# A change to a kernel

A Trainium2 kernel in raw Bass. Each change is traced through the code before it is run; then its result is given, and at the end why.

## The inputs

From the reference program:

~~~python
kernel_name = 'mk_vit_tower_d2_tok_img256_r4_e4b103'
~~~

The reference program's inputs, by name, type and shape:

~~~text
x: float32 [4, 3, 224, 224]
L0_tok_ln1_g: float32 [192]
L0_tok_ln1_b: float32 [192]
L0_tok_W1: float32 [192, 64]
L0_tok_b1: float32 [64]
L0_tok_ln2_g: float32 [64]
L0_tok_ln2_b: float32 [64]
L0_tok_Wp1: float32 [64, 64]
L0_tok_bp1: float32 [64]
L0_tok_lnp_g: float32 [64]
L0_tok_lnp_b: float32 [64]
L0_tok_Wp2: float32 [64, 64]
L0_tok_bp2: float32 [64]
L0_attn_wq: float32 [64, 64]
L0_attn_wk: float32 [64, 64]
L0_attn_wv: float32 [64, 64]
L0_attn_wa: float32 [64, 128]
L0_attn_wg: float32 [64, 64]
L0_attn_wo: float32 [64, 64]
L0_attn_gn_weight: float32 [64]
L0_attn_gn_bias: float32 [64]
L0_attn_bias: float32 [64]
L0_ffn_sW1: float32 [64, 64]
L0_ffn_sb1: float32 [64]
L0_ffn_sW2: float32 [64, 128]
L0_ffn_sb2: float32 [128]
L0_ffn_sW3: float32 [128, 64]
L0_ffn_sb3: float32 [64]
L0_ffn_eW1: float32 [4, 64, 128]
L0_ffn_eb1: float32 [4, 128]
L0_ffn_eW2: float32 [4, 128, 64]
L0_ffn_eb2: float32 [4, 64]
L0_ffn_eW3: float32 [4, 64, 64]
L0_ffn_eb3: float32 [4, 64]
L0_ffn_gW: float32 [64, 4]
L0_ffn_gb: float32 [4]
L1_attn_Q: float32 [8, 32, 64]
L1_attn_K: float32 [8, 32, 64]
L1_attn_VO: float32 [8, 64, 64]
L1_ffn_router_w: float32 [8, 64]
L1_ffn_w1: float32 [8, 64, 64]
L1_ffn_b1: float32 [8, 64]
L1_ffn_w2: float32 [8, 64, 64]
L1_ffn_b2: float32 [8, 64]
~~~

## The kernel

This version passes the check below. Parts that the changes do not touch are left out, as marked.

~~~python
from contextlib import ExitStack
import numpy as np
import concourse.bass as bass
from concourse import mybir
from concourse.alu_op_type import AluOpType as ALU
F32 = mybir.dt.float32
F32R = mybir.dt.float32r
ACT = mybir.ActivationFunctionType
AX = mybir.AxisListType
B, C, IMG, PS = 4, 3, 224, 8
NP = IMG // PS
TOK = NP * NP
HALF = TOK // 2
HCOL = NP // 2
D = 64
FEAT = C * PS * PS
KF = FEAT // 2
REP = 3
EPS = 1e-5
T = 112
NT = TOK // T
REST = HALF % T
OROWS = D + REST
HEADS, R = 8, 32
HG = 4
NH = B * HEADS
LEAD = 14
HEAD_HALVES = 2 * NT
RING = 3
E0, E1 = 4, 8
PAIRS = E1 // 2
GT = 98
NGT = HALF // GT
# ... lines 34 to 39 stand in the diff
        self.n, self.reg = start, 0
    def one(self):
        self.n += 1
        return 1
# ... lines 44 to 48 left out
    before = {t: t.n for t in per}
# ... lines 50 to 57 left out
TABLE_A = [("ident", 128), ("w1_t", FEAT), ("c64", D), ("ln1_g", 2), ("ln1_b", 2), ("b1", 1),
           ("wp1_t", 128), ("wp2_t", 128), ("wo_t", 128), ("wp2", 128),
           ("wg", 128), ("wo", 128), ("sw1", 128), ("ew1", E0 * 128), ("ew2", E0 * D),
           ("ew3", E0 // 2 * D), ("sw2", 2 * 128), ("sw3", D), ("gw", R), ("eb3", 128),
# ... lines 62 to 69 left out
    at, out = 0, {}
# ... lines 71 to 77 left out
def build(nc, x, table_a, table_b, out):
    ctx = ExitStack()
    with ctx:
        def sem(name):
            return ctx.enter_context(nc.semaphore(name))
        def sb(stack, name, shape, dt=F32):
            return stack.enter_context(nc.sbuf_tensor(name, shape, dt))
        wb = sb(ctx, "wb", [128, WIDTH_B])
        H = sb(ctx, "H", [128, B, HALF])
        xhat = sb(ctx, "xhat", [128, B, HALF])
        eps = sb(ctx, "eps", [128, 1])
# ... lines 89 to 95 stand in the diff
        mT = sb(ctx, "mT", [2 * NT, T], F32R)
        reg1 = ExitStack()
        state = sb(reg1, "state", [128, B, HALF])
        act = sb(reg1, "act", [128, B, HALF])
# ... lines 100 to 129 left out
        QKH = sb(reg1, "QKH", [128, 2, B * 2, TOK], F32R)
        QKL = sb(reg1, "QKL", [128, 2, B * 2, TOK], F32R)
        reg2 = ExitStack()
        wa = sb(reg2, "wa", [128, WIDTH_A])
        XF = sb(reg2, "XF", [D, B, TOK])
        sq = sb(reg2, "sq", [128, B, HALF])
# ... lines 136 to 151 stand in the diff
        sqm = sb(reg1, "sqm", [128, B, HALF])
        rsm = sb(reg1, "rsm", [128, HALF])
        wT1 = sb(reg1, "wT1", [96, B, HALF], F32R)
        mb2r = sb(reg1, "mb2r", [96, 2, 128], F32R)
# ... lines 156 to 162 left out
        P = ctx.enter_context(nc.psum_tensor("P", [128, 8, 512], F32))
        def bank(n, w=HALF):
            return P[:, n, 0:w]
        def A(name, rows=128):
            lo, hi = COLS_A[name]
            return wa[0:rows, lo:hi]
        def Bt(name, rows=128):
            lo, hi = COLS_B[name]
            return wb[0:rows, lo:hi]
        def col(name, n=0, rows=128):
# ... lines 173 to 179 left out
        pixels_in, wa_in, wb_in = sem("pixels_in"), sem("wa_in"), sem("wb_in")
        xf_in = [sem(f"xf_in{b}") for b in range(B)]
        vec_step, act_step = sem("vec_step"), sem("act_step")
        pair_full, pair_done, turned_full, turned_done = sem("pair_full"), sem("pair_done"), sem("turned_full"), sem("turned_done")
        gate_full, gate_used, base_ready = sem("gate_full"), sem("gate_used"), sem("base_ready")
        out_full, out_done = sem("out_full"), sem("out_done")
        w1_full, w1_ready, wp1_full, wp1_ready = sem("w1_full"), sem("w1_ready"), sem("wp1_full"), sem("wp1_ready")
        eps_set, woy_ready, sel0_ready, sel1_ready = sem("eps_set"), sem("woy_ready"), sem("sel0_ready"), sem("sel1_ready")
        stats_ready, sd_ready, xn_ready = sem("stats_ready"), sem("sd_ready"), sem("xn_ready")
        turned, xT_ready, patch_full, t0_done = sem("turned"), sem("xT_ready"), sem("patch_full"), sem("t0_done")
        vo_full, vb_ready = sem("vo_full"), sem("vb_ready")
        bias_in, bias_full, rows0_cleared = sem("bias_in"), sem("bias_full"), sem("rows0_cleared")
        means_set, copied, rstd_full = sem("means_set"), sem("copied"), sem("rstd_full")
        centred, squared, var_full, rstd_ready, normed = (sem("centred"), sem("squared"), sem("var_full"),
                                                          sem("rstd_ready"), sem("normed"))
        main_full, silu_ready, h0_ready = sem("main_full"), sem("silu_ready"), sem("h0_ready")
        h_ready = sem("h_ready")
        rows_cleared, logits_read = sem("rows_cleared"), sem("logits_read")
        logits_out, logits_turned = sem("logits_out"), sem("logits_turned")
        logits_full, expo_in, expo_out, gates_ready = (sem("logits_full"), sem("expo_in"), sem("expo_out"),
                                                       sem("gates_ready"))
        hid_full, hid_done = sem("hid_full"), sem("hid_done")
        wbc_full, wbc_done, moe_full = sem("wbc_full"), sem("wbc_done"), sem("moe_full")
        qk_full, qk_hi, qk_lo = sem("qk_full"), sem("qk_hi"), sem("qk_lo")
        qk_raw, pool_hi, qk_split = sem("qk_raw"), sem("pool_hi"), sem("qk_split")
# ... lines 205 to 210 stand in the diff
        st_full, exp_done, av_done, ctx_done = sem("st_full"), sem("exp_done"), sem("av_done"), sem("ctx_done")
        proj_full, proj_done = sem("proj_full"), sem("proj_done")
        added, summed, join_full = sem("added"), sem("summed"), sem("join_full")
        stored = [sem(f"stored{b}") for b in range(B)]
        block = ctx.enter_context(nc.Block())
# ... lines 216 to 218 left out
        XV_BANK = 7
# ... lines 220 to 225 left out
        MAX_BANKS, SCORE_BANK, OUT_BANK = (0, 1, 2, 6), 3, 7
        CTX_AT = 2
        CTX_BANK = SCORE_BANK + CTX_AT
        MAX_ROWS, FIRST_ROWS = (MAX_BANKS[3], 0), (XV_BANK, 0)
        OUT_AT = (3, 5)
        EARLY, LAST = range(B - 1), B - 1
# ... lines 232 to 276 left out
        def score_bank(j):
            return SCORE_BANK + j % RING
# ... lines 279 to 304 left out
        rows = out.rearrange("b (k i h j cd) d -> b i k h j (cd d)", k=REP, i=NP, h=2, j=OJ)
        BY_ACT = {(1, 1): range(REP), (2, 1): range(1), (B - 1, 1): range(REP)}
        def store(queue, b, j, copies):
            queue.wait_ge(out_done, 2 * b + 2)
            for k in copies:
                queue.dma_start(rows[b, :, k, :, j, :], OT[j * NP:(j + 1) * NP, b, :, :]).then_inc(stored[b], 16)
        @block.sync
        def _(sync):
# ... lines 313 to 316 left out
            sync.dma_start(wa[:, EARLY_A:WIDTH_A], table_a[:, EARLY_A:WIDTH_A]).then_inc(wb_in, 16)
            sync.dma_start(wb[:, :], table_b).then_inc(wb_in, 16)
            def features_in(b):
                sync.wait_ge(normed, 4 * ATT + b + 1)
# ... lines 321 to 326 stand in the diff
                    sync.wait_ge(qk_lo, queries)
                for dst, src in ((Qs[0:R, s, :], QKH[rows, 0, i, :]), (Qs[R:2 * R, s, :], QKH[rows, 0, i, :]),
                                 (Qs[2 * R:3 * R, s, :], QKL[rows, 0, i, :])):
# ... lines 330 to 341 stand in the diff
                    sync.dma_start(Qs[96 + r:97 + r, s, :].bitcast(F32), mT[r * NT:(r + 1) * NT, :].bitcast(F32)).then_inc(mrow_in[s], 16)
            features_in(0)
            fill_stacks(0, 0, queries=2, keys=4)
            fill_stacks(0, 1)
# ... lines 346 to 349 left out
            sync.wait_ge(xv_done, 1)
            sync.wait_ge(vb_ready, 1)
            fill_values(0, 0, 0)
            rows_to_stack(0, 0)
# ... lines 354 to 359 stand in the diff
                    fill_stacks(i + 1, s)
# ... lines 361 to 366 stand in the diff
                heads(2 * b + 1, b + 1, 0)
            sync.wait_ge(qk_split, 4)
            repeat(sync, 0, B - 1, {}, image)
            heads(2 * B - 2, B - 1, 1)
# ... lines 371 to 380 left out
        def _(scalar):
# ... lines 382 to 417 left out
            def rstd(dst, variance, small):
                nc.scalar.activation(dst, variance, ACT.Ln, bias=small).then_inc(act_step, steps.one())
                scalar.wait_ge(act_step, steps.now())
                nc.scalar.activation(dst, dst, ACT.Exp, scale=-0.5).then_inc(rstd_ready, 1)
            def norm(S):
                if S != TOK2:
                    nc.scalar.preload_act_table_set(LN_EXP)
                for b in range(B):
# ... lines 426 to 428 left out
                    rows = state[:, b, :] if S == TOK2 else xhat[:, b, :] if S == MOE0 else rows_bank(S, b)
# ... lines 430 to 460 left out
            for b in range(B + 1):
# ... lines 462 to 482 left out
                if b == 2:
                    nc.scalar.preload_act_table_set(LN_EXP)
                    scalar.wait_ge(var_full, ATT + 1)
                    rstd(rs[0:R, :], P[0:R, 4, 0:HALF], eps[0:R, :])
            def project_high(n):
                q, g = QK_ORDER[n]
                for h in range(2):
                    scalar.wait_ge(qk_full, 2 * n + h + 1)
                    nc.scalar.activation(QKH[:, q, g, h * HALF:(h + 1) * HALF], bank(FIRST_RING[n % 2][h]), ACT.Copy)\
                      .then_inc(qk_hi, 1)
            def project_raw(b, n):
                q, g = QK_ORDER[n]
                m = RAW.index((b, n))
                for h in range(2):
                    scalar.wait_ge(qk_full, 8 * b + 2 * n + h + 1)
                    nc.scalar.activation(QKL[:, q, 2 * b + g, h * HALF:(h + 1) * HALF].bitcast(F32),
                                         bank(raw_banks(m)[h]), ACT.Copy).then_inc(qk_raw, 1)
# ... lines 500 to 507 stand in the diff
                scalar.wait_ge(centred, 4 * (ATT - GATE) + b + 1)
                nc.scalar.activation(sq[:, b, :], bank(3 + b), ACT.Square).then_inc(squared, 1)
            scalar.wait_ge(var_full, ATT + 2)
            rstd(rs[:, :], bank(7), eps[:, :])
# ... lines 512 to 514 left out
            def max_rows(i, s, place):
                n, at = place
                scalar.wait_ge(turn_full, 4 * i + s + 1)
                nc.scalar.activation(mT[:, :], P[0:2 * NT, n, at:at + T], ACT.Copy).then_inc(turn_done, 1)
            for j in range(LEAD):
                if j == 8:
                    max_rows(0, 0, FIRST_ROWS)
                for kind, *at in BETWEEN.get(j, ()):
                    if kind == "qk":
                        project_raw(*at)
                    else:
# ... lines 526 to 533 stand in the diff
                if not first:
                    scalar.wait_ge(proj_full, n)
                nc.scalar.activation(CT[:, :], bank(CTX_BANK), ACT.Copy).then_inc(ctx_done, 1)
            def half_distance(k):
                n = slice(0, NROWS) if k == 0 else slice(NROWS, None)
                scalar.wait_ge(expo_in, 4 + k)
                nc.scalar.activation(gate1.e21[:, n], gate1.d21[:, n], ACT.Tanh, scale=-0.5).then_inc(expo_out, 1)
            def four_heads(i, first=False, final=False):
                for s in range(4):
# ... lines 543 to 546 left out
                    for u in range(NT):
# ... lines 548 to 563 left out
            def gelu(m):
                scalar.wait_ge(pair_full, m + 1)
                n = hidden_pair(m)
                nc.scalar.activation(g1[:, m // PAIRS, m % PAIRS, :, :], P[:, n:n + 2, 0:HALF], ACT.Gelu,
                                     bias=Bt("mb1")[:, m % PAIRS:m % PAIRS + 1]).then_inc(pair_done, 1)
# ... lines 569 to 576 left out
            def rows_out_of(b, part):
                c0, c1 = OUT_PARTS[part]
                scalar.wait_ge(out_full, 2 * b + part + 1)
                nc.scalar.activation(OT[:, b, :, :].rearrange("p h (c d) -> p h c d", d=D)[:, :, c0:c1, :],
                                     P[0:OJ * NP, block_bank(b, part), 0:(c1 - c0) * 128].rearrange("p (c h d) -> p h c d", h=2, d=D),
                                     ACT.Copy).then_inc(out_done, 1)
# ... lines 583 to 591 left out
        def _(pool):
            pool.wait_ge(t0_done, GROUPS)
            nc.gpsimd.memset(gate0.wsp[:, :, :].bitcast(F32), 0.0).then_inc(rows0_cleared, 1)
            for m, (b, n) in enumerate(RAW):
                for q, g in (QK_ORDER[n],):
                    for h in range(2):
                        k = 2 * m + h
                        cols = (slice(None), q, 2 * b + g, slice(h * HALF, (h + 1) * HALF))
                        pool.wait_ge(qk_raw, k + 1)
                        nc.gpsimd.tensor_copy(QKH[cols], QKL[cols].bitcast(F32)).then_inc(pool_hi, 1)
                        pool.wait_ge(pool_hi, k + 1)
                        nc.gpsimd.tensor_tensor(QKL[cols], QKL[cols].bitcast(F32), QKH[cols].bitcast(F32), ALU.subtract)\
                          .then_inc(qk_split, 1)
            def add_head(b, h):
                pool.wait_ge(proj_done, HEADS * b + h + 1)
                if h == 0:
                    nc.gpsimd.tensor_copy(OUT[:, b, :], part[:, 0, :]).then_inc(added, 1)
# ... lines 609 to 619 stand in the diff
            for b in EARLY:
                base(b)
            add_head(B - 1, HEADS - 2)
            base(LAST)
        @block.tensor
        def _(pe):
            def mm(dst, lhsT, rhs, start=True, stop=True, **more):
                return nc.tensor.matmul(dst, lhsT, rhs, start=start, stop=stop, **more)
# ... lines 628 to 634 left out
            def turn(g, p):
                pe.wait_ge(xn_ready, g + 1)
                for q in range(4):
                    for k in range(2):
                        last = mm(P[0:KF, 2 * p + k, q * T:(q + 1) * T], xn[:, p, q, k * KF:(k + 1) * KF], A("ident", T)[:, 0:T])
# ... lines 640 to 661 left out
            def norm(S, source=None, count=None, meanwhile=None):
                if source is not None:
                    for b in range(B):
                        pe.wait_ge(source, count(b))
                        mm(bank(b), Bt("center"), H[:, b, :]).then_inc(centred, 1)
# ... lines 667 to 674 left out
                for b in range(B):
                    if S != TOK2:
                        pe.wait_ge(copied, B * (S - POOL3) + b + 1)
                    rows = slice(b * R, (b + 1) * R)
                    mm(rstd_bank(S, b), spread[rows, :], rstd_buf(S)[rows, :]).then_inc(rstd_full, 1)
            pe.wait_ge(wb_in, 32)
            def centred_weights():
# ... lines 682 to 686 left out
                mm(P[:, 2, 128:256], A("wo_t"), Bt("center")).then_inc(wp1_full, 1)
# ... lines 688 to 701 left out
            for b in range(B):
                pe.wait_ge(normed, 4 * TOK2 + b + 1)
                mm(bank(b), wp1g[:, :], xhat[:, b, :]).then_inc(main_full, 1)
# ... lines 705 to 737 left out
                    last = nc.tensor.transpose(P[0:GT, 4, ct * 128:(ct + 1) * 128], gate.lt[:, ct * GT:(ct + 1) * GT], Bt("ident"))
# ... lines 739 to 756 left out
            def shared_first(b):
                mm(bank(bank_of(("s1", b), 0)), A("sw1"), xhat[:, b, :]).then_inc(hid_full, 1)
            def first_layer(b, amid=None):
                for e in range(E0):
                    if e == ROWS_AT and amid is not None:
                        amid()
                    for h in range(2):
                        n, rows = bank_of(("l1", b, e, h), 0), slice(h * D, (h + 1) * D)
                        mm(bank(n), ew1[rows, e, :], xhat[rows, b, :]).then_inc(hid_full, 1)
# ... lines 766 to 776 left out
            def broadcast_gate(sel, rows, n):
                if n >= 2:
                    pe.wait_ge(wbc_done, n - 1)
                mm(bank(WBC_BANKS[n % 2]), sel, rows).then_inc(wbc_full, 1)
            qk = A("qk").rearrange("p (q g h n) -> p q g h n", q=2, g=2, h=2)
            def project_pair(b, n):
                q, g = QK_ORDER[n]
                for h in range(2):
# ... lines 785 to 795 left out
                    rows = slice(h * D, (h + 1) * D)
                    mm(bank(banks[h]), qk[rows, q, g, h, :], xhat[rows, b, :]).then_inc(qk_full, 1)
            def centre(b):
# ... lines 799 to 801 left out
                mm(bank(max(4, 3 + b)), Bt("center"), H[:, b, :]).then_inc(centred, 1)
# ... lines 803 to 809 left out
            def spread_rstd(images, ready):
                pe.wait_ge(rstd_ready, ready)
                for b in images:
                    pe.wait_ge(copied, B * (ATT - POOL3) + b + 1)
                    rows = slice(b * R, (b + 1) * R)
                    mm(bank(max(4, 3 + b)), spread[rows, :], rs[rows, :]).then_inc(rstd_full, 1)
# ... lines 816 to 824 left out
            for b in range(B):
                second_layer(b, 1)
                pe.wait_ge(hid_done, HID["s1", b] + 1)
                for h in range(2):
                    rows = slice(h * D, (h + 1) * D)
                    mm(bank(bank_of(("s2", b, h), 0)), sw2[rows, h, :], s1[rows, :]).then_inc(hid_full, 1)
# ... lines 831 to 846 left out
                for part in range(2):
                    mm(bank(7), eb3r[:, part, :], wT0[:, :], part == 0, False, skip_group_check=True)
                for h in range(2):
                    mm(P[h * D:(h + 1) * D, 7, 0:HALF], A("sw3"), s2[:, h, :], False, False, skip_group_check=True)
# ... lines 851 to 855 left out
                for m in range(E0):
# ... lines 857 to 860 left out
                    last = mm(P[h * D:(h + 1) * D, 7, 0:HALF], ew3[:, m // 2, :], h2[:, m // 2, h, :], False,
                              m // 2 == E0 // 2 - 1, skip_group_check=True)
                last.then_inc(moe_full, 1)
            centre(2)
            centre(3)
            variances(range(B), 7)
            for n in range(2, 4):
# ... lines 868 to 886 stand in the diff
                    pe.wait_ge(slot_in[s], 96 * (i + 1))
                if back is not None:
                    pe.wait_ge(max_done, half - back + 1)
                mm(P[0:T, bank_, 0:HALF], Qs[0:96, s, t * T:(t + 1) * T], Ks[0:96, s, c * HALF:(c + 1) * HALF]).then_inc(max_full, 1)
            def max_turn(i, s, place):
                n, at = place
                pe.wait_ge(mhl_ready, 4 * i + s + 1)
                nc.tensor.transpose(P[0:2 * NT, n, at:at + T], mhl[:, :].bitcast(F32), Bt("ident", T)[:, 0:T]).then_inc(turn_full, 1)
            def score_half(i, s, u, c, first):
                k = HEAD_HALVES * (4 * i + s) + 2 * u + c
                j = 2 * u + c
                if u == 0 and c == 0:
                    pe.wait_ge(mrow_in[s], 32 * (i + 1))
                if j == CTX_AT and not (first and s == 0):
# ... lines 901 to 919 stand in the diff
                    pe.wait_ge(ctx_done, n + 1)
                    if not first:
                        pe.wait_ge(proj_done, n)
                    for k in range(2):
# ... lines 924 to 931 left out
            def join(b, n):
                if b in EARLY:
                    pe.wait_ge(max_done, HEAD_HALVES * NH)
# ... lines 935 to 937 left out
                for k in range(HALF // T):
                    for h in range(2):
                        mm(P[h * D:(h + 1) * D, n, k * T:(k + 1) * T], OUT[0:T, b, (2 * k + h) * D:(2 * k + h + 1) * D],
                           Bt("ident", T)[:, 0:T])
                for h in range(2):
                    own = slice(h * D, h * D + REST)
                    last = mm(P[h * D:(h + 1) * D, n, HALF - REST:HALF], OUT[own, b, (NT - 1) * D:NT * D], Bt("ident")[own, own])
                last.then_inc(join_full, 1)
            def centre_rows(b, n):
                pe.wait_ge(h_ready, 2 * B + b + 1)
                mm(bank(n), Bt("center"), H[:, b, :]).then_inc(centred, 1)
# ... lines 949 to 955 left out
            def spread_rows(images, n):
                pe.wait_ge(rstd_ready, FIRST_ROUND + (LAST in images))
                for b in images:
                    rows = slice(0, R) if b == LAST else slice(b * R, (b + 1) * R)
                    mm(bank(n + b % B if b != LAST else n), spread[rows, :], rsm[rows, :]).then_inc(rstd_full, 1)
# ... lines 961 to 966 left out
            def turn_router(images, n):
                rows = len(images) * R
# ... lines 969 to 973 left out
            def four_heads(i, first=False, final=False):
                for s in range(4):
                    ahead, more = (i + (s >= 2), (s + 2) % 4), not (final and s >= 2)
                    for u in range(NT):
                        if final and s == 2 and u in (0, 2, 4):
                            join(u // 2, u // 2)
                        if final and s == 3:
                            if u == 0:
                                spread_rows(EARLY, 0)
                            elif u == 2:
                                router(EARLY, 0)
                            elif u == 4:
# ... lines 986 to 995 left out
                                max_half(*ahead, u, c, max_bank(j), last_max(j))
                            score_half(i, s, u, c, first)
                    if final and s == 2:
                        for b in EARLY:
# ... lines 1000 to 1009 stand in the diff
                if j == 8:
                    pe.wait_ge(xv_done, 2)
                    max_turn(0, 0, FIRST_ROWS)
                for c in range(2):
                    max_half(0, j // 7, j % 7, c, (2 * j + c + 1) % RING, RING if j > 1 or (j, c) == (1, 1) else None)
# ... lines 1015 to 1019 left out
            pe.wait_ge(xv_done, B)
# ... lines 1021 to 1024 left out
            mw1 = Bt("mw1").rearrange("p (e n) -> p e n", e=PAIRS)
            mw2 = Bt("mw2").rearrange("p (e n) -> p e n", e=PAIRS)
            def hidden_layer(m):
                if m == 0:
                    pe.wait_ge(logits_read, 1)
                if m == 1:
                    pe.wait_ge(exp_done, HEAD_HALVES * NH)
# ... lines 1032 to 1035 left out
                for h in range(2):
                    rows = slice(h * D, (h + 1) * D)
# ... lines 1038 to 1076 left out
            pe.wait_ge(ctx_done, NH)
# ... lines 1078 to 1125 left out
        def _(vector):
            steps = Tally()
            def own():
# ... lines 1129 to 1133 left out
            nc.vector.memset(Ks[96:98, :, :].bitcast(F32), 1.0).then_inc(ones_set, 1)
# ... lines 1135 to 1175 left out
            def norm(S, between=None):
                for b in squared_by_vector(S):
                    wait_centred(vector, S, b)
                    nc.vector.tensor_tensor(square_buf(S)[:, b, :], state[:, b, :], state[:, b, :], ALU.mult).then_inc(squared, 1)
# ... lines 1180 to 1194 left out
                for b in range(B):
# ... lines 1196 to 1198 left out
                    nc.vector.tensor_tensor((act if S == GATE else xhat)[:, b, :], (state if S == TOK2 else xhat)[:, b, :],
                                            rstd_bank(S, b), ALU.mult).then_inc(normed, 1)
            def weights():
# ... lines 1202 to 1208 left out
                nc.vector.tensor_scalar(ycol[:, :], col("gn_w"), 0.0, col("gn_b"), ALU.mult, ALU.add).then_inc(vec_step, steps.one())
                own()
                nc.vector.tensor_tensor(biasc[:, 0:1], biasc[:, 0:1], P[:, 0, 0:1], ALU.add).then_inc(wp1_ready, 1)
                nc.vector.tensor_scalar(woy[:, :], A("wo"), ycol[:, :], None, ALU.mult)
                nc.vector.tensor_scalar(woyc[:, :], P[:, 2, 128:256], ycol[:, :], None, ALU.mult).then_inc(woy_ready, 1)
            def later_operands():
                vector.wait_ge(vo_full, 1)
                for h in range(2):
                    part_ = slice(h * D, (h + 1) * D)
                    at = h * (D + 1)
                    nc.vector.tensor_copy(VB[part_, :, at:at + D], P[part_, 5, 0:HEADS * D].rearrange("p (e d) -> p e d", d=D))
                    last = nc.vector.tensor_copy(VB[part_, :, at + D], wa[part_, COLS_A["e63"][0]:COLS_A["e63"][1]].broadcast_to([D, HEADS]))
# ... lines 1221 to 1223 left out
                split_weights(eb3r[:, 0, :], eb3r[:, 1, :], A("eb3", 96)).then_inc(sel0_ready, 1)
            vector.wait_ge(wb_in, 32)
            own()
            nc.vector.tensor_copy(means[:, 0:2], Bt("mean")[:, 0:128:D]).then_inc(vec_step, steps.one())
# ... lines 1228 to 1233 stand in the diff
            def tokenizer_out():
                for b in range(B):
                    vector.wait_ge(main_full, B + b + 1)
                    nc.vector.tensor_scalar(H[:, b, :], main_bank(GATE, b), col("bp2"), None, ALU.add).then_inc(h0_ready, 1)
            def gate_out():
                vector.wait_ge(h0_ready, B)
                for b in range(B):
                    vector.wait_ge(main_full, 3 * B + b + 1)
                    nc.vector.scalar_tensor_tensor(H[:, b, :], main_bank(MOE0, b), col("abias"), H[:, b, :], ALU.add, ALU.add)\
# ... lines 1243 to 1245 left out
            def tt(o, a, b_, op):
                nc.vector.tensor_tensor(o, a, b_, op).then_inc(vec_step, steps.one())
                own()
            def reduce(o, a, op):
                nc.vector.tensor_reduce(o, a, AX.X, op).then_inc(vec_step, steps.one())
                own()
# ... lines 1252 to 1254 left out
            def gating():
                N, E = B * NGT * 2, E0
# ... lines 1257 to 1263 left out
                nc.vector.tensor_tensor(gate.dif, gate.a[:, :, :], over(gate.m), ALU.subtract).then_inc(expo_in, 1)
                vector.wait_ge(expo_in, 1)
                nc.vector.scalar_tensor_tensor(gate.s1[:, :, :], gate.dif, 0.0, idx, ALU.is_equal, ALU.mult)                  .then_inc(vec_step, steps.one())
# ... lines 1267 to 1269 left out
                nc.vector.scalar_tensor_tensor(gate.p[:, :, :], gate.s1[:, :, :], -1e30, gate.dif, ALU.mult, ALU.add)                  .then_inc(vec_step, steps.one())
                own()
                nc.vector.tensor_reduce(gate.d21, gate.p[:, :, :], AX.X, ALU.max).then_inc(expo_in, 1)
# ... lines 1273 to 1279 left out
                nc.vector.scalar_tensor_tensor(gate.d21, gate.e21, -1.0, gate.v1[:, :], ALU.add, ALU.mult).then_inc(expo_in, 1)
# ... lines 1281 to 1284 left out
                nc.vector.tensor_scalar(gate.v1[:, :], gate.e21, 0.5, 0.5, ALU.mult, ALU.add).then_inc(vec_step, steps.one())
                nc.vector.tensor_scalar(gate.v2[:, :], gate.e21, -0.5, 0.5, ALU.mult, ALU.add).then_inc(vec_step, steps.one())
# ... lines 1287 to 1295 left out
                nc.vector.tensor_tensor(lo, w, hi.bitcast(F32), ALU.subtract).then_inc(gates_ready, 1)
            copy_logits(gate0, 1)
            gating()
            def times_gate(n, buf):
                vector.wait_ge(wbc_full, n + 1)
                nc.vector.tensor_tensor(buf, bank(WBC_BANKS[n % 2]), buf, ALU.mult).then_inc(wbc_done, 1)
            for b in range(B):
# ... lines 1303 to 1307 left out
                if b == 0:
                    vector.wait_ge(centred, 4 * (ATT - GATE) + 1)
                    nc.vector.tensor_copy(xhat[:, 0, :], bank(4)).then_inc(copied, 1)
                    vector.wait_ge(copied, B * (ATT - POOL3) + 1)
                    nc.vector.tensor_tensor(sq[:, 0, :], xhat[:, 0, :], xhat[:, 0, :], ALU.mult).then_inc(squared, 1)
                elif b == 1:
                    vector.wait_ge(rstd_full, B * ATT + 1)
                    nc.vector.tensor_tensor(xhat[:, 0, :], xhat[:, 0, :], bank(4), ALU.mult).then_inc(normed, 1)
# ... lines 1316 to 1321 left out
            for b in range(1, B):
                vector.wait_ge(squared, B * ATT + b + 1)
                nc.vector.tensor_copy(xhat[:, b, :], bank(3 + b)).then_inc(copied, 1)
            for b in range(1, B):
                vector.wait_ge(rstd_full, B * ATT + b + 1)
                nc.vector.tensor_tensor(xhat[:, b, :], xhat[:, b, :], bank(3 + b), ALU.mult).then_inc(normed, 1)
            def row_max(i, s, t, c, n):
                vector.wait_ge(max_full, HEAD_HALVES * (4 * i + s) + 2 * t + c + 1)
                nc.vector.tensor_reduce(mx[:, s % 2, c, t:t + 1], bank(n)[0:T, :], AX.X, ALU.max)\
                  .then_inc(max_done, 1)
            def minus_max(i, s, turns):
# ... lines 1333 to 1337 left out
                nc.vector.tensor_scalar(mhl[:, 0:NT], mxf[:, :], -1.0, None, ALU.mult).then_inc(vec_step, steps.one())
                own()
                nc.vector.scalar_tensor_tensor(mhl[:, NT:2 * NT], mxf[:, :], -1.0, mhl[:, 0:NT].bitcast(F32),
                                               ALU.mult, ALU.subtract).then_inc(mhl_ready, 1)
            def divide(i, s, first=False):
# ... lines 1343 to 1350 left out
                nc.vector.tensor_tensor(part[:, s % 3, :].rearrange("p (t d) -> p t d", d=D), got[:, :, 0:D],
                                        zi[:, :].unsqueeze(2).broadcast_to([OROWS, NT, D]), ALU.mult).then_inc(proj_done, 1)
# ... lines 1353 to 1373 left out
            def operands():
                nc.vector.tensor_copy(sel1r[:, :, :, :], Bt("sel1", 96).rearrange("p (e h n) -> p e h n", e=PAIRS, h=2))\
                  .then_inc(sel1_ready, 1)
                split_weights(mb2r[:, 0, :], mb2r[:, 1, :], Bt("mb2", 96)).then_inc(sel1_ready, 1)
            def join_rows(b, n):
                vector.wait_ge(join_full, b + 1)
                nc.vector.tensor_tensor(H[:, b, :], bank(n), H[:, b, :], ALU.add).then_inc(h_ready, 1)
            def centred_rows(b, n):
# ... lines 1382 to 1385 left out
                nc.vector.tensor_copy(xhat[:, b, :], bank(n)).then_inc(copied, 1)
                if b == LAST:
                    vector.wait_ge(copied, B * (MOE1 - POOL3) + b + 1)
                    nc.vector.tensor_tensor(sqm[:, b, :], xhat[:, b, :], xhat[:, b, :], ALU.mult).then_inc(squared, 1)
            def normalised(b, n):
                vector.wait_ge(copied, B * (MOE1 - POOL3) + b + 1)
                vector.wait_ge(rstd_full, B * MOE1 + b + 1)
                nc.vector.tensor_tensor(xhat[:, b, :], xhat[:, b, :], bank(n), ALU.mult).then_inc(normed, 1)
            def copy_router(images, n):
                rows = len(images) * R
                vector.wait_ge(logits_full, 2 + (LAST in images))
                nc.vector.tensor_copy(gate1.lt[0:rows, :], P[0:rows, n, 0:HALF]).then_inc(logits_out, 1)
# ... lines 1398 to 1406 left out
            def route(images, bank_, stage):
                k, E = int(LAST in images), E1
                n = slice(NROWS, None) if k else slice(0, NROWS)
                N = len(images) * NGT * 2
# ... lines 1411 to 1415 left out
                if stage == 0:
# ... lines 1417 to 1422 left out
                    nc.vector.scalar_tensor_tensor(s1, p, 0.0, idx, ALU.is_equal, ALU.mult).then_inc(vec_step, steps.one())
# ... lines 1424 to 1426 left out
                if stage == 1:
                    nc.vector.scalar_tensor_tensor(p, s1, -1e30, p, ALU.mult, ALU.add).then_inc(vec_step, steps.one())
# ... lines 1429 to 1487 left out
class Gate:
    def __init__(self, tile, E):
        N = B * NGT * 2
# ... lines 1491 to 1498 left out
def kernel(**inputs):
# ... lines 1500 to 1539 left out
    def gate_biases(v):
        E = v.shape[0]
# ... lines 1542 to 1583 left out
~~~

## The check

Each version is built for the chip and then run in the instruction-level simulator with its race detector on. The run must end, and the outputs must be finite and agree with the reference within bounds. A version can fail by a data race, a semaphore race, a deadlock, NaN or inf, wrong values, a read of memory that it has not written, or a refusal by the build. The simulator fills memory that was never written with NaN and refuses most reads of bytes that still belong to an earlier tile.

## Change 1, to the kernel above

~~~diff
--- before.py
+++ after.py
@@ -34,6 +34,10 @@
 NQ = 2 * NGT
 HROWS = 98
 OJ, OC = 2, HCOL // 2
+KT = 128
+NK = TOK // KT
+LEFT = TOK - NK * KT
+COPIES = KT // LEFT
 GROUPS = 7
 class Tally:
     def __init__(self, start=0):
@@ -89,7 +93,8 @@
         means = sb(ctx, "means", [128, R])
         spread = sb(ctx, "spread", [128, 128])
         VB = sb(ctx, "VB", [128, HEADS, 2 * D + 2])
-        XV = sb(ctx, "XV", [T, B, NT, D])
+        XV = sb(ctx, "XV", [KT, B, NK, D])
+        masks = sb(ctx, "masks", [KT, 4])
         mx = sb(ctx, "mx", [T, 2, 2, NT])
         mxf = sb(ctx, "mxf", [T, NT])
         mhl = sb(ctx, "mhl", [T, 2 * NT], F32R)
@@ -136,16 +141,24 @@
         rs = sb(reg2, "rs", [128, HALF])
         reg2.close()
         reg2 = ExitStack()
-        XVs = sb(reg2, "XVs", [T, 4, NT * D])
+        XVs = sb(reg2, "XVs", [KT, 4, NK * D])
         VBs = sb(reg2, "VBs", [128, 4, 2 * D + 2])
-        PT = sb(reg2, "PT", [T, NT, TOK])
+        PT = sb(reg2, "PT", [KT, NK, TOK])
+        E = sb(reg2, "E", [KT, HALF])
+        Z = sb(reg2, "Z", [KT, HALF], F32R)
+        VLs = sb(reg2, "VLs", [KT, 4, 2 * D], F32R)
         CT = sb(reg2, "CT", [128, HALF])
         zi = sb(reg2, "zi", [OROWS, NT])
         part = sb(reg2, "part", [OROWS, 3, NT * D])
-        OUT = sb(reg2, "OUT", [OROWS, B, NT * D])
-        sb(reg2, "past_norm", [128, 160])
+        whole = sb(reg2, "OUT", [128, B, NT * D])
+        OUT = whole[0:OROWS, :, :]
         Qs = sb(reg2, "Qs", [HROWS, 4, TOK], F32R)
-        Ks = sb(reg2, "Ks", [HROWS, 4, TOK], F32R)
+        Ks = sb(reg2, "Ks", [HROWS, 4, TOK + KT], F32R)
+        left = whole[:, 1, 0:B * D].rearrange("p (b d) -> p b d", d=D)
+        left_lo = whole[:, 2, 0:B * D].rearrange("p (b d) -> p b d", d=D)
+        XL = [whole[0:D, 3, b * KT:(b + 1) * KT] if b < B - 1 else whole[0:D, 1, B * D:B * D + KT] for b in range(B)]
+        left_hi = sb(reg2, "left_hi", [KT, B, D], F32R)
+        VL = sb(reg2, "VL", [KT, B, 2 * D], F32R)
         reg2.close()
         reg1.close()
         reg1 = ExitStack()
@@ -205,6 +218,9 @@
         xv_full, xv_done, ones_set = sem("xv_full"), sem("xv_done"), sem("ones_set")
         slot_in = [sem(f"slot_in{s}") for s in range(4)]
         value_in = [sem(f"value_in{s}") for s in range(4)]
+        left_in = [sem(f"left_in{s}") for s in range(4)]
+        masks_set, left_step, left_ready = sem("masks_set"), sem("left_step"), sem("left_ready")
+        z_hi, z_ready, keys_left = sem("z_hi"), sem("z_ready"), sem("keys_left")
         mrow_in = [sem(f"mrow_in{s}") for s in range(4)]
         max_full, max_done, mhl_ready = sem("max_full"), sem("max_done"), sem("mhl_ready")
         turn_full, turn_done = sem("turn_full"), sem("turn_done")
@@ -321,6 +337,8 @@
                 for h in range(2):
                     sync.dma_start(XF[:, b, h * HALF:(h + 1) * HALF],
                                    xhat[h * D:(h + 1) * D, b, :]).then_inc(xf_in[b], 16)
+                sync.dma_start(XL[b].rearrange("p (c k) -> p c k", k=LEFT),
+                               xhat[D:2 * D, b, HALF - LEFT:HALF].unsqueeze(1).broadcast_to([D, COPIES, LEFT])).then_inc(xf_in[b], 16)
             def fill_stacks(i, s, queries=0, keys=0):
                 rows = slice(s * R, (s + 1) * R)
                 if queries:
@@ -330,12 +348,14 @@
                     sync.dma_start(dst.bitcast(F32), src.bitcast(F32)).then_inc(slot_in[s], 16)
                 if keys:
                     sync.wait_ge(qk_lo, keys)
-                for dst, src in ((Ks[0:R, s, :], QKH[rows, 1, i, :]), (Ks[R:2 * R, s, :], QKL[rows, 1, i, :]),
-                                 (Ks[2 * R:3 * R, s, :], QKH[rows, 1, i, :])):
+                for dst, src in ((Ks[0:R, s, 0:TOK], QKH[rows, 1, i, :]), (Ks[R:2 * R, s, 0:TOK], QKL[rows, 1, i, :]),
+                                 (Ks[2 * R:3 * R, s, 0:TOK], QKH[rows, 1, i, :])):
                     sync.dma_start(dst.bitcast(F32), src.bitcast(F32)).then_inc(slot_in[s], 16)
             def fill_values(b, group, s):
                 sync.dma_start(XVs[:, s, :], XV[:, b, :, :].rearrange("p t d -> p (t d)")).then_inc(value_in[s], 16)
                 sync.dma_start(VBs[:, s, :], VB[:, group * 4 + s, :]).then_inc(value_in[s], 16)
+            def fill_left(b, s):
+                sync.dma_start(VLs[:, s, :].bitcast(F32), VL[:, b, :].bitcast(F32)).then_inc(left_in[s], 16)
             def rows_to_stack(i, s):
                 sync.wait_ge(turn_done, 4 * i + s + 1)
                 for r in range(2):
@@ -354,6 +374,9 @@
             for s in range(1, 4):
                 fill_values(0, 0, s)
             rows_to_stack(0, 1)
+            sync.wait_ge(left_ready, 2)
+            for s in range(4):
+                fill_left(0, s)
             def heads(i, b, group):
                 for s in range(4):
                     sync.wait_ge(st_full, HEAD_HALVES * (4 * i + s + 1))
@@ -361,6 +384,7 @@
                     rows_to_stack(i + (s >= 2), (s + 2) % 4)
                     sync.wait_ge(proj_full, 4 * i + s + 1)
                     fill_values(b, group, s)
+                    fill_left(b, s)
             def image(b):
                 heads(2 * b, b, 1)
                 sync.wait_ge(qk_split, 2 * len(RAW))
@@ -500,8 +524,9 @@
             def values_out(b):
                 scalar.wait_ge(xv_full, b + 1)
                 nc.scalar.activation(XV[:, b, :, 0:D - 1],
-                                     P[0:T, XV_BANK, 0:NT * D].rearrange("p (t d) -> p t d", d=D)[:, :, 0:D - 1],
-                                     ACT.Copy).then_inc(xv_done, 1)
+                                     P[0:KT, XV_BANK, 0:NK * D].rearrange("p (t d) -> p t d", d=D)[:, :, 0:D - 1],
+                                     ACT.Copy)
+                nc.scalar.activation(left[:, b, 0:D - 1], P[0:KT, XV_BANK, NK * D:NK * D + D - 1], ACT.Copy).then_inc(xv_done, 1)
             for n in range(2):
                 project_high(n)
             for b in range(1, B):
@@ -526,8 +551,15 @@
                         values_out(*at)
             def exp_half(n, s, u, c):
                 scalar.wait_ge(st_full, HEAD_HALVES * n + 2 * u + c + 1)
-                nc.scalar.activation(PT[:, u, c * HALF:(c + 1) * HALF],
-                                     P[0:T, score_bank(2 * u + c), 0:HALF],
+                if u == 0:
+                    own = slice(c * D, (c + 1) * D)
+                    dst = E[own, :]
+                    if c == 0 and not (isinstance(n, int) and n == 0):
+                        scalar.wait_ge(z_ready, 2 * n)
+                else:
+                    own = slice(0, KT)
+                    dst = PT[:, u - 1, c * HALF:(c + 1) * HALF]
+                nc.scalar.activation(dst, P[own, score_bank(2 * u + c), 0:HALF],
                                      ACT.Exp, scale=float(D) ** -0.5).then_inc(exp_done, 1)
             def context_out(n, first):
                 scalar.wait_ge(av_done, 7 * n + 7)
@@ -609,11 +641,51 @@
                 else:
                     pool.wait_ge(added, HEADS * b + h)
                     nc.gpsimd.tensor_tensor(OUT[:, b, :], OUT[:, b, :], part[:, h % HG % 3, :], ALU.add).then_inc(added, 1)
+            def left_operands():
+                pool.wait_ge(xv_done, B)
+                pool.wait_ge(masks_set, 1)
+                nc.gpsimd.memset(left[:, :, D - 1:D], 1.0).then_inc(left_step, 1)
+                pool.wait_ge(left_step, 1)
+                nc.gpsimd.tensor_copy(left_hi[:, :, :], left[:, :, :]).then_inc(left_step, 1)
+                pool.wait_ge(left_step, 2)
+                nc.gpsimd.tensor_tensor(left_lo[:, :, :], left[:, :, :], left_hi[:, :, :].bitcast(F32), ALU.subtract).then_inc(left_step, 1)
+                pool.wait_ge(left_step, 3)
+                nc.gpsimd.tensor_scalar(left[:, :, :], left_hi[:, :, :].bitcast(F32), masks[:, 0:1], None, ALU.mult).then_inc(left_step, 1)
+                nc.gpsimd.tensor_scalar(left_lo[:, :, :], left_lo[:, :, :], masks[:, 1:2], None, ALU.mult).then_inc(left_step, 1)
+                pool.wait_ge(left_step, 5)
+                nc.gpsimd.tensor_tensor(left[:, :, :], left[:, :, :], left_lo[:, :, :], ALU.add).then_inc(left_step, 1)
+                pool.wait_ge(left_step, 6)
+                for h in range(2):
+                    nc.gpsimd.tensor_scalar(VL[:, :, h * D:(h + 1) * D], left[:, :, :], masks[:, 2 + h:3 + h], None, ALU.mult)\
+                      .then_inc(left_ready, 1)
+            def split_left(n):
+                pool.wait_ge(exp_done, HEAD_HALVES * n + 2)
+                if n:
+                    pool.wait_ge(av_done, 7 * n)
+                nc.gpsimd.tensor_copy(Z[:, :], E[:, :]).then_inc(z_hi, 1)
+                pool.wait_ge(z_hi, n + 1)
+                for own in (slice(32, 64), slice(96, 128)):
+                    nc.gpsimd.tensor_tensor(Z[own, :], E[own, :], Z[own, :].bitcast(F32), ALU.subtract).then_inc(z_ready, 1)
+                pool.wait_ge(z_ready, 2 * n + 2)
+            def last_keys(n):
+                i, s = n // 4, n % 4
+                pool.wait_ge(slot_in[s], 96 * (i + 1))
+                nc.gpsimd.tensor_copy(Ks[:, s, TOK:TOK + KT].rearrange("p (c k) -> p c k", k=LEFT),
+                                      Ks[:, s, NK * KT:TOK].bitcast(F32).unsqueeze(1).broadcast_to([HROWS, COPIES, LEFT])).then_inc(keys_left, 1)
+            for n in range(2):
+                last_keys(n)
+            left_operands()
+            split_left(0)
             for n in range(NH - 3):
+                last_keys(n + 2)
+                split_left(n + 1)
                 add_head(n // HEADS, n % HEADS)
+            last_keys(NH - 1)
+            split_left(NH - 2)
             pool.wait_ge(join_full, 1)
             nc.gpsimd.memset(gate1.wsp[:, :, :].bitcast(F32), 0.0).then_inc(rows_cleared, 1)
             add_head(B - 1, HEADS - 3)
+            split_left(NH - 1)
             def base(b):
                 pool.wait_ge(normed, 4 * MOE1 + b + 1)
                 nc.gpsimd.tensor_tensor(HX[:, b, :], H[:, b, :], xhat[:, b, :], ALU.add).then_inc(base_ready, 1)
@@ -868,19 +940,20 @@
                 project_pair(0, n)
             spread_rstd(range(1, B), ATT + 2)
             def turn_values(b):
-                pe.wait_ge(xf_in[b], 32)
+                pe.wait_ge(xf_in[b], 48)
                 if b == 0:
                     pe.wait_ge(ones_set, 1)
                     mm(P[0:OROWS, OUT_BANK, 0:NT * (D + 1)], Bt("mean", T)[:, 0:OROWS],
-                       XV[:, 2:4, :, :].rearrange("p b t d -> p (b t d)")[:, 0:NT * (D + 1)])
+                       XV[0:T, 2:4, :, :].rearrange("p b t d -> p (b t d)")[:, 0:NT * (D + 1)])
                 else:
                     pe.wait_ge(xv_done, b)
                 if b >= 2:
                     pe.wait_ge(turn_done, 1)
-                for t in range(NT):
-                    last = nc.tensor.transpose(P[0:T, XV_BANK, t * D:(t + 1) * D], XF[:, b, t * T:(t + 1) * T],
-                                               Bt("ident", D)[:, 0:D])
-                last.then_inc(xv_full, 1)
+                for t in range(NK):
+                    nc.tensor.transpose(P[0:KT, XV_BANK, t * D:(t + 1) * D], XF[:, b, t * KT:(t + 1) * KT],
+                                        Bt("ident", D)[:, 0:D])
+                mm(P[0:KT, XV_BANK, NK * D:(NK + 1) * D],
+                   XL[b], Bt("ident", D)[:, 0:D]).then_inc(xv_full, 1)
             def max_half(i, s, t, c, bank_, back):
                 half = HEAD_HALVES * (4 * i + s) + 2 * t + c
                 if t == 0 and c == 0:
@@ -901,19 +974,26 @@
                     pe.wait_ge(ctx_done, 4 * i + s)
                 elif not (first and s == 0 and j < RING):
                     pe.wait_ge(exp_done, k - last_score(j) + 1)
-                mm(P[0:T, score_bank(j), 0:HALF], Ks[:, s, u * T:(u + 1) * T],
-                   Qs[:, s, c * HALF:(c + 1) * HALF]).then_inc(st_full, 1)
+                if u == 0 and c == 0:
+                    pe.wait_ge(keys_left, 4 * i + s + 1)
+                keys = Ks[:, s, (u - 1) * KT:u * KT] if u else Ks[:, s, TOK:TOK + KT]
+                mm(P[0:KT, score_bank(j), 0:HALF], keys, Qs[:, s, c * HALF:(c + 1) * HALF]).then_inc(st_full, 1)
             def context_tile(i, s, u):
                 n = 4 * i + s
                 if u == 0:
                     pe.wait_ge(value_in[s], 32 * (i + 1))
                     pe.wait_ge(exp_done, HEAD_HALVES * (n + 1) - RING + 1)
-                elif 2 * u + 2 > HEAD_HALVES - RING + 1:
-                    pe.wait_ge(exp_done, HEAD_HALVES * n + 2 * u + 2)
+                elif 2 * u + 4 > HEAD_HALVES - RING + 1:
+                    pe.wait_ge(exp_done, HEAD_HALVES * n + 2 * u + 4)
                 for h in range(2):
                     last = mm(P[h * D:(h + 1) * D, CTX_BANK, 0:HALF], XVs[:, s, u * D:(u + 1) * D], PT[:, u, h * HALF:(h + 1) * HALF],
-                              u == 0, u == NT - 1, skip_group_check=True)
+                              u == 0, False, skip_group_check=True)
                 last.then_inc(av_done, 1)
+            def context_left(i, s):
+                n = 4 * i + s
+                pe.wait_ge(left_in[s], 16 * (i + 1))
+                pe.wait_ge(z_ready, 2 * n + 2)
+                mm(bank(CTX_BANK), VLs[:, s, :], Z[:, :], False, True, skip_group_check=True).then_inc(av_done, 1)
             def head_out(i, s, first, half):
                 n, W = 4 * i + s, D + 1
                 if half == 0:
@@ -1000,10 +1080,11 @@
                             centre_rows(b, b)
                     if not (first and s == 0):
                         head_rest((s - 1) % 4)
-                    for u in range(NT):
+                    for u in range(NK):
                         context_tile(i, s, u)
                         if final and s == 2 and u == 2:
                             row_variances(EARLY, 0)
+                    context_left(i, s)
             turn_values(0)
             pe.wait_ge(qk_raw, 4)
             for j in range(LEAD):
@@ -1228,6 +1309,11 @@
             for h in range(2):
                 last = nc.vector.tensor_copy(spread[h * D:(h + 1) * D, :], Bt("sel1", D)[:, 0:128])
             last.then_inc(means_set, 1)
+            nc.vector.tensor_reduce(masks[:, 0:2], Bt("ident").rearrange("p (g k c) -> p k g c", k=2, c=LEFT), AX.XY, ALU.add)
+            for h in range(2):
+                for half in range(2):
+                    last = nc.vector.memset(masks[half * D:(half + 1) * D, 2 + h:3 + h], float(h == half))
+            last.then_inc(masks_set, 1)
             norm(TOK2, weights)
             norm(POOL3)
             later_operands()
~~~

### Trace

1. Hunks in order.
   - Constants: KT=128, NK=6, LEFT=16, COPIES=8.
   - `XV` becomes [128,4,6,64], and `masks` is added.
   - Region 2: `XVs` and `PT` are resized, and `E`, `Z`, `VLs`, `VL` and `left_hi` are added. `past_norm` goes. `left`, `left_lo` and `XL` are views of the OUT bytes, and `Ks` widens by 128.
   - New semaphores are `left_in`, `masks_set`, `left_step`, `left_ready`, `z_hi`, `z_ready` and `keys_left`.
   - Sync: `features_in` also fills `XL[b]`; `fill_stacks` limits its columns; `fill_left` is added.
   - Scalar: `values_out` and `exp_half` change. Pool: `left_operands`, `split_left` and `last_keys` are added.
   - Tensor: `turn_values`, the score keys and `context_tile` change, and `context_left` is added. Vector: `masks` is built.

2. Arithmetic of the split.
   - 784 = 6*128 + 16, and the 16 leftover keys are repeated 8 times.
   - At u=0 the score rows 0..63 are kept for query half 0 and rows 64..127 for half 1, through `own = slice(c * D, (c + 1) * D)`.
   - `Z` holds the rounded value on 0..31 and 64..95, and `E - Z` on 32..63 and 96..127.
   - `masks[:,0]` is one where (p//16) is even, and `masks[:,1]` where it is odd. In each half the four copies are hi*hi, lo*hi, hi*lo and lo*lo, whose sum is the full product.
   - `masks[:, 2+h]` zeroes the other half, so the single 128-column matmul puts half h in output rows h*64 onward. The values are right, the ones column included.

3. Counts per head.
   - `exp_done` still rises 14 and `av_done` rises 6+1=7, which matches `7 * n + 7`.
   - Tile u reads `PT[:, u]`, written by exponentials 2u+3 and 2u+4. The u=0 wait is 14n+12 and covers u up to 4 (2*4+4=12). At u=5, 14 > 12 gives a wait for 14n+14. Both agree.
   - `xf_in` is three DMAs, 48. `left_in` is 16 per group of four heads.

4. Reuse of `Z` and `E`.
   - `split_left(n)` waits `av_done` 7n, so the previous `context_left` has read `Z`.
   - The next head's u=0, c=0 exponential waits `z_ready` 2n, after both subtractions of head n-1. The wait on c=0 also precedes c=1 on the same queue.
   - `context_left` waits 2n+2. These close.

5. Could Pool deadlock? `split_left(n+1)` precedes `add_head(n)`.
   - For n=3, `split_left(4)` needs the first two exponentials of head 4 and `av_done` 28. Both come before the projection of head 4, so they do not need `add_head(3)`.
   - `last_keys(6)` at n=4 needs slot 2 refilled, which needs `st_full` of head 2, already past.
   - `left_operands` needs `xv_done` 4, which is reached in the lead part. Its place in `BETWEEN` is left out, but `pe.wait_ge(xv_done, B)` follows the lead. No cycle is visible.

6. `last_keys` reads rows 0..97.
   - Rows 96 and 97 come from the Vector memset of `Ks[96:98, :, :]`, not from `slot_in`. That memset is early in Vector's stream; later Vector increments (`normed`) lead through PE and ScalarE to Pool by `qk_raw`. It is ordered.
   - The refill of a slot waits for all `st_full` of its head, and that head's first score waited for `keys_left`.

7. Region 2 in floats per partition, new layout.
   - `XVs` ends at 1536, `VBs` 2056, `PT` 6760, `E` 7152, `Z` 7544, `VLs` 8056, `CT` 8448, `zi` 8455 (8456 padded), `part` 9800, OUT 11592. `Qs` starts at 11592.
   - Old layout: 1792, 2312, 7800, `CT` 8192, `zi` 8200, `part` 9544, OUT 11336, pad 11496. `Qs` started at 11496.
   - So `Qs` moves up by 96 and stays past whatever `past_norm` guarded.

8. What did the pad guard?
   - The first region 2 is `wa`, `XF` (3136), `sq` (1568) and `rs` (392), with `rs` last. `WIDTH_A` is partly left out, so its end cannot be summed.
   - `fill_stacks(0, 0, queries=2, keys=4)` can write `Qs` before `spread_rstd(range(1, B), ATT + 2)` reads `rs`. A pad named `past_norm` is needed exactly when `rs` ends after 11336, and it suffices when `rs` ends by 11496.
   - On that inference `rs` starts between 10944 and 11104.

9. Where do the new early writes land?
   - OUT image 3 starts at 9800+1344=11144. `XL[0]` is 11144..11272, `XL[1]` to 11400, `XL[2]` to 11528, all on partitions 0..63. `XL[3]` is at 10504..10632.
   - `XL[0]` therefore lies wholly inside `rs` for every end in that range.

10. Who orders `XL[0]` against `rs`?
   - `features_in(0)` waits only for `normed` 4*ATT+1. Vector gives that in its b==1 pass, after `rstd_full` for image 0.
   - ScalarE later waits for `var_full` ATT+2 and runs `rstd(rs[:, :], bank(7), eps[:, :])`, which writes and rewrites all 128 partitions of `rs`. PE then reads `rs` rows 32..63 for image 1.
   - The XL DMA's only increment is `xf_in[0]`, and the only printed wait on it is PE's in `turn_values(0)`, after the spread. Nothing makes ScalarE's write wait for the DMA or the DMA wait for ScalarE. It is a race, and in the likely timing `XL[0]` is overwritten by reciprocal deviations.

11. Images 1 and 2.
   - `XL[1]` waits for `normed` of image 1, which follows the spread read of rows 32..63. The images 2 and 3 rows (64..127) are outside XL's partitions. These are ordered.
   - `XL[3]` and `left` touch `sq`, whose variance reads precede `var_full` and the later norms, so these close too.

12. Remaining places.
   - Bank 7 takes 7*64=448 columns, within 512.
   - The `masks` tensor_reduce has no increment, but the later memset on the same queue carries one, and Pool waits for it.
   - Pool touches no PSUM. `XVs` and `VLs` DMAs follow `proj_full`, after the head's last context matmul.
   - OUT image 1 is rewritten by `add_head` well after `left_operands`.

13. Weighing: the arithmetic and counts hold. The open fault is the `XL[0]` DMA into bytes that `rs` still uses, resting on where `rs` ends. It would be met as a data race before any wrong value is compared.

Verdict before the run: it fails with a data race (chance of passing: 32 in 100).

### Result

The version passed the check. It also gave the right result on a Trainium2 chip.

## Why change 1 passed

A near version failed with a data race:

~~~text
RaceCondition: Serialization hazard (Pool instruction with Q7 core 0 reading SBUF partitions 32-47 then Pool instruction with Q7 core 2 reading SBUF partitions 32-47): the earlier instruction is Pool instruction #74 and engine Pool is only synchronized with Pool instructions through #73 when the current instruction issues; two Q7 cores both reading, or both writing, the same 16 SBUF partitions at the same time can corrupt data and hang the Pool engine (seen on trn2 hardware). Make the Pool engine wait for the earlier instruction's completion before it issues the current one.
Earlier instruction:
[cut]
~~~

From that version to this one:

~~~diff
--- before.py
+++ after.py
@@ -667,4 +667,5 @@
                 for own in (slice(32, 64), slice(96, 128)):
                     nc.gpsimd.tensor_tensor(Z[own, :], E[own, :], Z[own, :].bitcast(F32), ALU.subtract).then_inc(z_ready, 1)
+                pool.wait_ge(z_ready, 2 * n + 2)
             def last_keys(n):
                 i, s = n // 4, n % 4
~~~

The place where this could most easily have broken is the end of `split_left`. Its subtractions run on `slice(32, 64)` and `slice(96, 128)`. The Q7 cores are counted from the operand's start partition, a settled rule, so core 0 handles partitions 32-47 in the first subtraction. A Pool instruction starting at partition 0 gives those partitions to core 2.

The next Pool instruction can be one that starts at partition 0. After `split_left(0)` it is the copy in `last_keys(2)`, which reads `Ks` from partition 0 over `HROWS` rows. Its `slot_in` wait says nothing about the subtractions. `pool.wait_ge(z_ready, 2 * n + 2)` makes Pool wait for both subtractions of head n first.

The near version lacks only that line. Its message names core 0 then core 2, both reading partitions 32-47, with Pool synchronized only through the instruction before the earlier one. That fits `z_hi` covering the copy into `Z` but not the first subtraction. The pair is likely that subtraction and `last_keys(2)`, since the message is cut. The rule that reads alone conflict comes from the message.

The two subtractions cover different partitions, so they need no wait between them. `left_operands` works from partition 0 throughout. The trace's checks of the leftover-key split, the masks and the `exp_done` and `av_done` counts recount correctly.

The trace in hindsight. Step 8 went wrong: "A pad named `past_norm` is needed exactly when `rs` ends after 11336". That took a buffer's name as proof of an address. The end of `rs` is `WIDTH_A` plus 5096 floats, and no printed line puts it between 11336 and 11496. Steps 9, 10 and 13 then built a race on that range. Step 11's statement that `XL[3]` and `left` touch `sq` rests on the same range and is equally unproven. Step 10's missing order between the `XL[0]` DMA and ScalarE's write of `rs` is real, but it matters only if the bytes overlap. The clean run under the race detector speaks against an overlap, so the passing version likely does not have this fault. The forecast should have weighed it as a mere possibility.

Step 4 closed `Z` and `E` across engines and never compared Pool with itself. No step set the start partitions 32 and 96 beside the operands of `last_keys` and `add_head`, which start at partition 0, or said what the trailing `z_ready` wait is for. `for own in (slice(32, 64), slice(96, 128))`, followed by that wait, showed both.

To carry over. When a change adds Pool instructions whose operands start at a partition other than 0, map each Q7 core to its partitions from that start, and look for a completion wait or an explicit drain before the next Pool instruction in which another core touches the same 16 partitions, both reading or both writing them. An overlap inferred from a pad's name is a possibility, not an address.
